# A change to a kernel

A Trainium2 kernel in raw Bass. Each change is traced through the code before it is run; then its result is given, and at the end why.

## The inputs

From the reference program:

~~~python
kernel_name = 'mk_decoder_postln_d2_seqx_r8_8bd1a4'
~~~

The reference program's inputs, by name, type and shape:

~~~text
x: float32 [2, 512, 128]
ctx_1024: float32 [2, 77, 128]
L0_attn_w_attn: float32 [384, 128]
L0_attn_b_attn: float32 [384]
L0_attn_w_proj: float32 [128, 128]
L0_attn_b_proj: float32 [128]
L0_xattn_Wq: float32 [128, 128]
L0_xattn_Wk: float32 [128, 128]
L0_xattn_Wv: float32 [128, 128]
L0_xattn_Wo: float32 [128, 128]
L0_xattn_lambda_param: float32 []
L0_xattn_ln1_g: float32 [128]
L0_xattn_ln1_b: float32 [128]
L0_xattn_ln2_g: float32 [128]
L0_xattn_ln2_b: float32 [128]
L0_xattn_ffn_w1: float32 [128, 512]
L0_xattn_ffn_b1: float32 [512]
L0_xattn_ffn_w2: float32 [512, 128]
L0_xattn_ffn_b2: float32 [128]
L0_ffn_Wr: float32 [128, 8]
L0_ffn_br: float32 [8]
L0_ffn_W1: float32 [8, 128, 128]
L0_ffn_b1: float32 [8, 128]
L0_ffn_W2: float32 [8, 128, 128]
L0_ffn_b2: float32 [8, 128]
L1_attn_time_decay: float32 [128]
L1_attn_time_first: float32 [128]
L1_attn_time_mix_k: float32 [1, 1, 128]
L1_attn_time_mix_v: float32 [1, 1, 128]
L1_attn_time_mix_r: float32 [1, 1, 128]
L1_attn_Wk: float32 [128, 128]
L1_attn_Wv: float32 [128, 128]
L1_attn_Wr: float32 [128, 128]
L1_attn_Wo: float32 [128, 128]
L1_xattn_Wq: float32 [128, 128]
L1_xattn_bq: float32 [128]
L1_xattn_Wk: float32 [128, 128]
L1_xattn_bk: float32 [128]
L1_xattn_Wv: float32 [128, 128]
L1_xattn_bv: float32 [128]
L1_xattn_Wo: float32 [128, 128]
L1_xattn_bo: float32 [128]
L1_ffn_w1_w: float32 [512, 128]
L1_ffn_w1_s: float32 [512]
L1_ffn_w2_w: float32 [512, 128]
L1_ffn_w2_s: float32 [512]
L1_ffn_h1_w: float32 [512, 512]
L1_ffn_h1_s: float32 [512]
L1_ffn_h2_w: float32 [512, 512]
L1_ffn_h2_s: float32 [512]
L1_ffn_w3_w: float32 [128, 512]
L1_ffn_w3_s: float32 [128]
~~~

## The kernel

This version passes the check below. Parts that the changes do not touch are left out, as marked.

~~~python
from contextlib import ExitStack
import concourse.bass as bass
from concourse import mybir
F32 = mybir.dt.float32
BF16 = mybir.dt.bfloat16
U32 = mybir.dt.uint32
ALU = mybir.AluOpType
ACT = mybir.ActivationFunctionType
AX = mybir.AxisListType
P = 128
NB = 2
T = 512
TT = T // P
NKEY = 77
NE = 8
TOPK = 2
NF = 4
EPS = 1e-5
VW = 32
H0, D0 = 16, 8
HX = (8, 16)
DX = (16, 8)
QPART = (0, 0, 1, 1, 0, 2)
KPART = (0, 1, 0, 1, 2, 0)
NS = len(QPART)
AUG0 = NS * D0
AUGX = (NS * DX[0], 64)
ONES = 1.0 + 0x3F80 / 2.0 ** 23
G = 4
NG0 = H0 // G
FIRST = {"q": 1, "val": 1, "split": 3, "stack": 16 * NS, "msc": TT * HX[0] // G, "mx": TT * HX[0] // G, "mt": 1,
         "mval": 1, "msplit": 3, "maug": 48, "sc": HX[0], "exp": HX[0], "pv": HX[0] // G,
         "den": HX[0] // G, "div": HX[0] // G, "out": 1}
LN_EXP = "natural_log_exp_and_others"
SCORE_BANKS = ((0, 1, 2, 6), (5, 6))
RING_BANKS = ((4, 5), (4,))
OUT_BANKS = ((3, 7), (7, 7))
NEG = -1e38
MAX_UNITS = [(0, 0, 4), (1, 0, 2), (1, 2, 2)] + [(i, h, 1) for i in (2, 3) for h in range(G)]
NM = len(MAX_UNITS)
EXP_UNITS = [[(h, 0, 0)] for h in range(G)] + [[(h, 3, 0), (h, 1, 128)] for h in range(G)] \
    + [[(0, 2, 0), (1, 2, 256)], [(2, 2, 0), (3, 2, 256)]]
NX = len(EXP_UNITS)
DIAGONALS = [(T, 1)] * G + [(P, 2)] * G + [(256, 2)] * 2
VALUE_UNITS = {"values0": range(0, 4), "values1": range(4, 8), "values2": range(8, 10)}
NPROB = 8
LAG = 1.95
PACE = (13.0, 17.0)
CAUSAL = ("max", "rowmax", "score", "values0", "values1", "values2", "denominator", "divide", "project")
def causal_items():
    items = []
    for n in range(NB * NG0):
        items += [(n + j / NM, "max", n, j) for j in range(NM)]
        items.append((n + 1 + 1.5 / NM, "rowmax", n, 0))
        parts = [("score", n, 0), ("score", n, 1), ("values1", n - 1, 0), ("score", n, 2), ("score", n, 3),
                 ("values2", n - 1, 0), ("score", n, 4), ("denominator", n - 1, 0), ("score", n, 5),
                 ("score", n, 6), ("divide", n - 1, 0), ("values0", n, 0), ("score", n, 7), ("score", n, 8),
                 ("score", n, 9)]
        items += [(n + LAG + k / len(parts), *part) for k, part in enumerate(parts) if part[1] >= 0]
    last = NB * NG0 - 1
    items += [(last + LAG + 1, "values1", last, 0), (last + LAG + 1.05, "values2", last, 0)]
    items += [(last + LAG + 1.1, "denominator", last, 0), (last + LAG + 1.12, "divide", last, 0)]
    for b in range(NB):
        items.append((PROJECT[b], "project", b, 0))
    return [(us(at), *i) for at, *i in sorted(items, key=lambda i: i[0])]
PROJECT = (NG0 + LAG + 0.95, 2 * NG0 + LAG + 1.25)
def us(groups):
    return PACE[0] * min(groups, PROJECT[0]) + PACE[1] * max(0, groups - PROJECT[0])
def later_steps():
    def norm(n):
        return [((f"norm_mean{n}",), 2.0), ((f"norm_var{n}",), 3.2)]
    def cross(L):
        groups = HX[L] // G
        out = [((f"cross_query{L}",), 11.0)]
        out += [((f"cross_max{L}", i, g), 0.5) for i in range(TT) for g in range(groups)]
        out += [((f"cross_rowmax{L}",), 7.0)]
        for g in range(groups + 1):
            if g < groups:
                out += [((f"cross_score{L}", G * g + k), 0.6) for k in (0, 1)]
            if g:
                out.append(((f"cross_values{L}", g - 1), 0.8))
            if g < groups:
                out += [((f"cross_score{L}", G * g + k), 0.6) for k in (2, 3)]
            if g:
                out += [((f"cross_den{L}", g - 1), 0.4), ((f"cross_div{L}", g - 1), 0.4)]
        return out + [((f"cross_out{L}",), 4.0)]
    chain = norm(0) + cross(0) + norm(1) + [(("ffn_up",), 3.5), (("ffn_down",), 4.5)] + norm(2) + norm(3)
    chain += [(("route",), 3.5), (("expert_up",), 3.0), (("expert_down",), 3.0)] + norm(4)
    chain += [(("mix_in",), 7.0), (("mix_scan",), 7.0), (("mix_divide",), 2.0), (("mix_out",), 2.0)] + norm(5)
    chain += cross(1) + norm(6) + [((step, j), 1.8) for step in ("gate",) for j in range(NF)]
    chain += [((step, j, k), 0.86) for step in ("hidden1", "hidden2") for j in range(NF) for k in range(NF)]
    chain += [(("down",), 4.5)] + norm(7)
    timed = []
    for b in range(NB):
        at = us(PROJECT[b]) + 1.5
        for (step, *args), takes in chain:
            timed.append((at, b, (step, b, *args)))
            at += takes
    return timed
def order():
    parts = [(at, 0, (kind, n, j, "", n // NG0 if kind != "project" else n, ())) for at, kind, n, j in causal_items()]
    parts += [(at, 1, ("", 0, 0, step, b, tuple(args))) for at, b, (step, _, *args) in later_steps()]
    return [part for _, _, part in sorted(parts, key=lambda p: p[:2])]
def decoder(nc, dram, out):
    ctx = ExitStack()
    with ctx:
        def sb(name, shape, dt=F32):
            return ctx.enter_context(nc.sbuf_tensor(name, shape, dt))
        def sem(name):
            return ctx.enter_context(nc.semaphore(name))
        def sems(name):
            return [sem(f"{name}_{b}") for b in range(NB)]
        w = {}
        for name, (shape, _) in LOADS.items():
# ... lines 115 to 121 left out
        col = {name: w["cols"][:, i:i + n] for name, i, n in COLS}
        def pair(name, shape, dt=F32):
            return [sb(f"{name}{b}", shape, dt) for b in range(NB)]
        xs = pair("xs", [P, T + 1])
        qe = pair("qe", [P, T])
# ... lines 127 to 134 left out
        vx = [sb(f"vx{L}", [NKEY, NB, HX[L], VW]) for L in range(2)]
        v0 = sb("v0", [P, NB, TT, H0, VW])
        probs = sb("probs", [P, NPROB, T])
        mx = pair("mx", [P, TT * H0])
# ... lines 139 to 147 left out
        route = pair("route", [1, 16])
# ... lines 149 to 152 left out
        scratch = [kstack[b][:, :, :].rearrange("p h t -> p (h t)").bitcast(F32).rearrange("p (j t) -> p j t", t=T)
                   for b in range(NB)]
        w4 = [wide[b][:, :].rearrange("p (j t) -> p j t", t=T) for b in range(NB)]
# ... lines 156 to 158 left out
        def state(b):
            return xs[b][:, 1:T + 1]
        def split_tiles(area, n):
            parts = area[:, 2 * n:2 * n + 3 * n // 2].bitcast(BF16).rearrange("p (i t) -> p i t", i=3)
            return area[:, 0:n], area[:, n:2 * n], parts
# ... lines 164 to 168 left out
        psum = ctx.enter_context(nc.psum_tensor("psum", [P, 8, 512], F32))
        def bank(i):
            return psum[:, i, :]
        def den_tile(b, g):
            return (rstd, sq)[g % 2][b][:, :]
        def cross_probs(L, b, h):
            free = [scratch[b][:, G + i, :] for i in range(G)] + [w4[b][:, 2, :], w4[b][:, 3, :]] \
                + [work[b][:, 0:T], work[b][:, T:2 * T]]
            at = free[h] if L == 0 else scratch[b][:, h % (2 * G), :]
            return at[0:NKEY, :]
        def own(b, i):
            return psum[:, 4 * b + i, :]
        s_load = {name: sem("load_" + name) for name in LOAD_GROUPS}
        def loaded(engine, name):
            group = next(g for g, names in LOAD_GROUPS.items() if name in names)
            n = len(LOAD_GROUPS[group]) if group != "x" else NB
            engine.wait_ge(s_load[group], 16 * n)
# ... lines 186 to 209 left out
        s_exp = sem("exp_done")
# ... lines 211 to 214 left out
        s_div = sem("divided")
        s_proj = sems("projected")
        s_wh = sem("load_wh")
        s_z, s_cent, s_sq, s_var, s_rstd, s_aff, s_x = (
            sems(n) for n in ("residual", "centered", "squared", "variance", "rstd", "gained", "state"))
# ... lines 220 to 225 left out
        s_up, s_relu, s_down = (sems(n) for n in ("ffn_up", "ffn_relu", "ffn_down"))
# ... lines 227 to 231 left out
        s_ga, s_gs, s_gb, s_gh, s_h1, s_g1, s_h2, s_g2, s_dn = (
            sems(n) for n in ("gate_a", "gate_silu", "gate_b", "gated", "hid1", "gelu1", "hid2", "gelu2", "down"))
        s_store = sem("stored")
        course = order()
        users = {i: [] for i in range(8)}
        ring = [part[0:3] for part in course if part[0] in ("max", "rowmax", "project")]
        for kind, n, j, _, b, _ in course:
            if kind == "score":
                users[SCORE_BANKS[b][(NX * n + j) % len(SCORE_BANKS[b])]].append((kind, n, j))
            if (kind, n, j) in ring:
                users[RING_BANKS[b][ring.index((kind, n, j)) % len(RING_BANKS[b])]].append((kind, n, j))
        def item_bank(kind, n, j=0):
            return bank(next(i for i in users if (kind, n, j) in users[i]))
        def out_bank(n):
            return OUT_BANKS[n // NG0][n % 2]
        block = ctx.enter_context(nc.Block())
        @block.sync
        def _(sp):
            def load(name):
                group = next(g for g, names in LOAD_GROUPS.items() if name in names)
                sp.dma_start(w[name][:], dram[name]).then_inc(s_load[group], 16)
# ... lines 253 to 261 left out
            def stack(dst, parts, which, d, done, split, n, value, m):
                for part in range(3):
                    if part == 0:
                        sp.wait_ge(value, m)
                    else:
                        sp.wait_ge(split, n + part + 1)
                    for s in range(NS):
                        if which[s] == part:
                            sp.dma_start(dst[d * s:d * (s + 1)], parts[:, part, :]).then_inc(done, 16)
# ... lines 271 to 277 left out
                    stack(kstack[b], k_split[b][2], KPART, D0, s_stack[u], s_qk_split, 3 * u, s_qk_val, u + 1)
                else:
                    stack(qstack[b], q_split[b][2], QPART, D0, s_stack[u], s_qk_split, 3 * u, s_qk_val, u + 1)
            for kind, n, j, step, b, at in course:
                if kind == "rowmax":
                    if n == 1:
                        for L in range(2):
# ... lines 285 to 315 left out
        def _(pe):
# ... lines 317 to 342 left out
            def turn(kind, n, j=0):
                i = next(i for i in users if (kind, n, j) in users[i])
                at = users[i].index((kind, n, j))
                if at > 0:
                    kind, n, j = users[i][at - 1]
                    if kind == "max":
                        pe.wait_ge(s_mx, NM * n + j + 1)
                    if kind == "rowmax":
                        pe.wait_ge(s_mval, n + 1)
                    if kind == "score":
                        pe.wait_ge(s_exp, NX * n + j + 1)
                    if kind == "project":
                        pe.wait_ge(s_z[n], 1)
                return bank(i)
            for kind, n, j, step, b, at in course:
                g = n % NG0
                if kind == "max":
                    i, h0, nh = MAX_UNITS[j]
# ... lines 361 to 373 left out
                if kind == "rowmax":
                    o = turn(kind, n)
                    pe.wait_ge(s_mx, NM * (n + 1))
                    pe.transpose(o[0:G * TT, 0:P], mx[n % 2][:, 0:G * TT], ident).then_inc(s_mt, 1)
                if kind == "score":
                    v = NX * n + j
                    if j == 0:
                        pe.wait_ge(s_maug, 48 * (n + 1))
                    o = turn(kind, n, j)
                    if v < len(SCORE_BANKS[0]):
                        pe.wait_ge(s_kx_val, 2)
                        pe.wait_ge(s_qk_val, 4)
                        pe.wait_ge(s_v0_out, 2)
# ... lines 387 to 393 left out
                if kind in VALUE_UNITS:
# ... lines 395 to 399 left out
                    for k, h, u, c in sorted(blocks):
                        width = T - P * k
                        mm = pe.matmul(psum[VW * h:VW * (h + 1), out_bank(n), P * k:T], v0[:, b, k, G * g + h, :],
                                       probs[:, (NX * n + u) % NPROB, c:c + width], start=k == 0, stop=k == 2,
                                       skip_group_check=True, tile_position=(0, VW * h))
                    mm.then_inc(s_pv, len(units))
                if kind == "project":
                    if b == 0:
                        loaded(pe, "o0")
                    pe.wait_ge(s_div, NG0 * (b + 1))
                    o = turn(kind, n)
                    for k in range(NG0):
                        mm = pe.matmul(o, w["o0"][:, P * k:P * (k + 1)], w4[b][:, k, :],
                                       start=k == 0, stop=k == NG0 - 1)
                    mm.then_inc(s_proj[b], 1)
                if step.startswith("norm_mean"):
                    pe.wait_ge(s_z[b], int(step[-1]) + 1)
                    pe.matmul(own(b, 0), center, z[b][:, :], start=True, stop=True).then_inc(s_cent[b], 1)
                if step.startswith("norm_var"):
                    pe.wait_ge(s_sq[b], int(step[-1]) + 1)
                    pe.matmul(own(b, 1), mean, sq[b][:, :], start=True, stop=True).then_inc(s_var[b], 1)
                for L in range(2):
# ... lines 422 to 427 left out
                    if step == f"cross_max{L}":
                        i, g = at
                        u = i * (HX[L] // G) + g
                        if u == 0:
                            pe.wait_ge(x_stack[b], L * FIRST["stack"] + 16 * NS)
                            pe.wait_ge(s_kx_stack, 2 * 16 * NS)
                        if u >= 4:
                            pe.wait_ge(x_mx[b], L * FIRST["mx"] + u - 3)
                        for k in range(G):
                            h = G * g + k
                            mm = pe.matmul(own(b, u % 4)[:, NKEY * k:NKEY * (k + 1)], q[:, h, P * i:P * (i + 1)],
                                           kx[L][:, h, NKEY * b:NKEY * (b + 1)], start=True, stop=True)
                        mm.then_inc(x_msc[b], 1)
                    if step == f"cross_rowmax{L}":
                        n = TT * HX[L]
                        pe.wait_ge(x_mx[b], L * FIRST["mx"] + TT * HX[L] // G)
                        pe.transpose(own(b, 2)[0:n, 0:P], xmx[b][:, 0:n], ident).then_inc(x_mt[b], 1)
                    if step == f"cross_score{L}":
# ... lines 446 to 448 left out
                        if h >= 2:
                            pe.wait_ge(x_exp[b], L * FIRST["exp"] + h - 1)
                        pe.matmul(own(b, h % 2)[0:NKEY, :], kx[L][:, h, NKEY * b:NKEY * (b + 1)], q[:, h, :],
                                  start=True, stop=True).then_inc(x_sc[b], 1)
                    if step == f"cross_values{L}":
                        g, = at
                        pe.wait_ge(x_exp[b], L * FIRST["exp"] + G * (g + 1))
                        if g >= 2:
                            pe.wait_ge(x_div[b], L * FIRST["div"] + g - 1)
                        for k in range(G):
                            h = G * g + k
                            mm = pe.matmul(own(b, 2 + g % 2)[VW * k:VW * (k + 1), :], vx[L][:, b, h, :],
                                           cross_probs(L, b, h), start=True, stop=True, skip_group_check=True,
                                           tile_position=(0, VW * k))
                        mm.then_inc(x_pv[b], 1)
                    if step == f"cross_out{L}":
                        ng = HX[L] // G
                        loaded(pe, "xo")
                        pe.wait_ge(x_div[b], L * FIRST["div"] + ng)
                        for k in range(ng):
                            c = P * (2 * L + k)
                            mm = pe.matmul(own(b, 0), w["xo"][:, c:c + P], w4[b][:, k, :],
                                           start=k == 0, stop=k == ng - 1)
                        mm.then_inc(x_out[b], 1)
                if step == "ffn_up":
                    loaded(pe, "ffn")
                    pe.wait_ge(s_x[b], 2)
                    for j in range(NF):
                        pe.matmul(own(b, j), w["ffn"][:, P * j:P * (j + 1)], qe[b][:, :],
                                  start=True, stop=True).then_inc(s_up[b], 1)
                if step == "ffn_down":
                    for j in range(NF):
                        pe.wait_ge(s_relu[b], max(j + 1, 1))
                        mm = pe.matmul(own(b, 0), w["ffn"][:, P * (NF + j):P * (NF + j + 1)], w4[b][:, j, :],
                                       start=j == 0, stop=j == NF - 1)
                    mm.then_inc(s_down[b], 1)
                if step == "route":
                    loaded(pe, "route")
# ... lines 487 to 506 left out
                            .then_inc(s_rk[b], 1)
                if step == "mix_out":
                    pe.wait_ge(s_rscan[b], MIX_DVE)
                    pe.matmul(own(b, 3), w["mix"][:, 3 * P:4 * P], scratch[b][:, 7, :],
                              start=True, stop=True).then_inc(s_rout[b], 1)
                if step == "gate":
                    loaded(pe, "gate")
                    pe.wait_ge(s_x[b], 6)
                    j, = at
                    if j >= 2:
                        pe.wait_ge(s_gs[b], j - 1)
                    pe.matmul(own(b, 2 * j % 4), w["gate"][:, P * j:P * (j + 1)], state(b),
                              start=True, stop=True).then_inc(s_ga[b], 1)
# ... lines 520 to 540 left out
        def _(act):
            def value_and_first(src, dst, first, bias, scale=1.0):
                if bias is None:
                    act.activation(dst, src, ACT.Copy, scale=scale)
                    return act.activation(first, src, ACT.Copy, scale=scale)
                act.activation(dst, src, ACT.Identity, bias=bias)
                return act.activation(first, src, ACT.Identity, bias=bias)
            def reciprocal(tile, chain, done):
                act.activation(tile, tile, ACT.Ln).then_inc(chain, 1)
                act.wait_ge(chain, done + 1)
                act.activation(tile, tile, ACT.Exp, scale=-1.0).then_inc(chain, 1)
            held = [None]
            def tables(name):
                if held[0] != name:
                    act.preload_act_table_set(name)
                    held[0] = name
# ... lines 557 to 565 left out
            for L in range(2):
                act.wait_ge(s_kx, 2)
                value, _, parts = kx_split[L]
                value_and_first(psum[:, 6, 256 * L:256 * L + NB * NKEY], value, parts[:, 0, :],
                                None if L == 0 else col["xbk"]).then_inc(s_kx_val, 1)
            for kind, n, j, step, b, at in course:
                if kind == "rowmax":
                    act.wait_ge(s_mt, n + 1)
                    if n >= 2:
# ... lines 575 to 603 left out
                for L in range(2):
# ... lines 605 to 621 left out
                    if step == f"cross_den{L}":
                        g, = at
                        act.wait_ge(x_den[b], L * FIRST["den"] + g + 1)
                        reciprocal(den_tile(b, g), x_rec[b], 2 * (L * FIRST["den"] + g))
                if step == "ffn_up":
                    for j in range(NF):
                        act.wait_ge(s_up[b], j + 1)
                        act.activation(w4[b][:, j, :], own(b, j), ACT.Relu, bias=col["ffn_b1"][:, j:j + 1]) \
                            .then_inc(s_relu[b], 1)
                if step == "expert_up":
                    tables("gelu_and_others")
                    for k in range(TOPK):
                        act.wait_ge(s_eup[b], k + 1)
                        act.activation(w4[b][:, k, :], own(b, k), ACT.Gelu,
                                       bias=work[b][:, MOE * k + 2 * P:MOE * k + 2 * P + 1]).then_inc(s_egelu[b], 1)
                if step == "mix_in":
                    for i in range(3):
# ... lines 639 to 672 left out
        def _(dve):
            def split_rest(value, rest, parts, chain, done):
                dve.tensor_tensor(rest, value, parts[:, 0, :], ALU.subtract).then_inc(chain, 1)
                dve.wait_ge(chain, done + 1)
                dve.tensor_copy(parts[:, 1, :], rest).then_inc(chain, 1)
                dve.wait_ge(chain, done + 2)
                dve.tensor_tensor(parts[:, 2, :], rest, parts[:, 1, :], ALU.subtract).then_inc(chain, 1)
# ... lines 680 to 699 left out
            dve.wait_ge(s_param, 2)
            dve.tensor_scalar(keep[:, 2:3], keep[:, 0:1], -1.0, 1.0, ALU.mult, ALU.add).then_inc(s_param, 1)
            dve.tensor_scalar(decay[:, 1:2], decay[:, 0:1], -1.0, None, ALU.mult).then_inc(s_param, 1)
            dve.tensor_scalar(omm[:, :], col["mix"], -1.0, 1.0, ALU.mult, ALU.add).then_inc(s_param, 1)
            for b in range(NB):
                dve.memset(xs[b][:, 0:1], 0.0).then_inc(s_param, 1)
            for kind, n, j, step, b, at in course:
                g = n % NG0
                if kind == "max":
                    i, h0, nh = MAX_UNITS[j]
# ... lines 710 to 731 left out
                if kind == "denominator":
                    dve.wait_ge(s_pv, NX * (n + 1))
                    dve.stream_shuffle(den_tile(b, n), bank(out_bank(n)), [D0] * VW).then_inc(s_den, 1)
                if kind == "divide":
                    dve.wait_ge(s_rec, 2 * (n + 1))
                    dve.tensor_tensor(w4[b][:, g, :], bank(out_bank(n)), den_tile(b, n), ALU.mult) \
                        .then_inc(s_div, 1)
                if kind == "project":
                    dve.wait_ge(s_proj[b], 1)
                    dve.scalar_tensor_tensor(out=z[b][:, :], in0=item_bank(kind, n), scalar=col["bo"], in1=state(b),
                                             op0=ALU.add, op1=ALU.add).then_inc(s_z[b], 1)
                if step.startswith("norm_var"):
                    n = int(step[-1])
# ... lines 745 to 760 left out
                for L in range(2):
                    if step == f"cross_query{L}":
                        dve.wait_ge(x_val[b], L * FIRST["val"] + 1)
                        split_rest(*q_split[b], x_split[b], L * FIRST["split"])
                    if step == f"cross_max{L}":
                        i, g = at
                        u = i * (HX[L] // G) + g
                        dve.wait_ge(x_msc[b], L * FIRST["msc"] + u + 1)
                        src = own(b, u % 4)[:, 0:G * NKEY].rearrange("p (h k) -> p h k", h=G)
                        dve.tensor_reduce(xmx[b][:, TT * G * g + i:TT * (G * (g + 1) - 1) + i + 1:TT], src, AX.X, ALU.max) \
                            .then_inc(x_mx[b], 1)
                    if step == f"cross_rowmax{L}":
                        n = TT * HX[L]
                        dve.wait_ge(x_mval[b], L * FIRST["mval"] + 1)
                        split_rest(xmt[b][0:n, 0, :], xmt[b][0:n, 1, :], xmp[b][0:n], x_msplit[b], L * FIRST["msplit"])
                    if step == f"cross_den{L}":
                        g, = at
                        dve.wait_ge(x_pv[b], L * FIRST["pv"] + g + 1)
                        dve.stream_shuffle(den_tile(b, g), own(b, 2 + g % 2), [DX[L]] * VW).then_inc(x_den[b], 1)
                    if step == f"cross_div{L}":
                        g, = at
                        dve.wait_ge(x_rec[b], 2 * (L * FIRST["den"] + g + 1))
                        if L == 0:
                            dve.scalar_tensor_tensor(out=w4[b][:, g, :], in0=own(b, 2 + g % 2),
                                                     scalar=keep[:, 2:3], in1=den_tile(b, g),
                                                     op0=ALU.mult, op1=ALU.mult).then_inc(x_div[b], 1)
                        else:
                            dve.tensor_tensor(w4[b][:, g, :], own(b, 2 + g % 2), den_tile(b, g), ALU.mult) \
                                .then_inc(x_div[b], 1)
                    if step == f"cross_out{L}":
                        dve.wait_ge(x_out[b], L * FIRST["out"] + 1)
                        if L == 0:
                            dve.tensor_tensor(z[b][:, :], own(b, 0), state(b), ALU.add).then_inc(s_z[b], 1)
                        else:
                            dve.scalar_tensor_tensor(out=z[b][:, :], in0=own(b, 0), scalar=col["xbo"],
                                                     in1=state(b), op0=ALU.add, op1=ALU.add).then_inc(s_z[b], 1)
                if step == "ffn_down":
                    dve.wait_ge(s_down[b], 1)
                    dve.scalar_tensor_tensor(out=z[b][:, :], in0=own(b, 0), scalar=col["ffn_b2"],
                                             in1=qe[b][:, :], op0=ALU.add, op1=ALU.add).then_inc(s_z[b], 1)
                if step == "route":
                    r = route[b]
                    dve.wait_ge(s_rt[b], 1)
                    dve.tensor_tensor(r[:, 0:NE], own(b, 2)[0:1, 0:NE], w["route"][0:1, NE:2 * NE], ALU.add) \
# ... lines 805 to 853 left out
                if step == "mix_divide":
                    s = scratch[b]
                    dve.wait_ge(s_rexp[b], 4)
                    dve.wait_ge(s_rscan[b], 13)
                    dve.tensor_tensor(s[:, 7, :], s[:, 0, :], s[:, 2, :], ALU.mult).then_inc(s_rscan[b], 1)
                if step == "mix_out":
                    dve.wait_ge(s_rout[b], 1)
                    dve.tensor_tensor(z[b][:, :], own(b, 3), state(b), ALU.add).then_inc(s_z[b], 1)
                if step == "gate":
                    j, = at
                    dve.wait_ge(s_gb[b], j + 1)
# ... lines 865 to 873 left out
        def _(pool):
            def fill(stack, first, end, value):
                return pool.memset(stack[first:end, :, :].rearrange("p h t -> p (h t)").bitcast(F32), value)
# ... lines 877 to 903 left out
                last = pool.memset(vx[L][:, :, :, DX[L]:DX[L] + 1], 1.0)
            last.then_inc(s_zero, 1)
            pool.wait_ge(s_zero, 12)
            for kind, n, j, step, b, at in course:
                if kind == "score":
                    v = NX * n + j
                    pool.wait_ge(s_exp, v + 1)
                    apart, m = DIAGONALS[j]
                    view = probs[:, v % NPROB, 0:apart * m].rearrange("p (m s) -> p m s", s=apart)[:, :, 0:P]
# ... lines 913 to 920 left out
                        pool.tensor_scalar(wmix[i][:, 0, :], wi, col["mix"][:, i:i + 1], None, ALU.mult) \
# ... lines 922 to 952 left out
MIX_DVE = 14
MOE = 2 * P + 2
def carried(area):
    return [area[:, (T + 1) * i:(T + 1) * (i + 1)] for i in range(3)]
_COLS = [("bq", 1), ("bk", 1), ("bo", 1), ("ln1_g", 1), ("ln1_b", 1), ("ln2_g", 1), ("ln2_b", 1), ("ffn_b1", NF),
# ... lines 958 to 963 left out
NCOL = _at
LOADS = {
# ... lines 966 to 971 left out
LOAD_GROUPS = {"x": ["x"], "qk": ["qk"], "cols": ["cols"], "const": ["const"],
# ... lines 973 to 977 left out
    def by_feature(a, heads):
        return a.reshape(*a.shape[:-1], heads, -1).swapaxes(-1, -2).reshape(a.shape)
    def column(a, n=1):
        return np.broadcast_to(a, (P,)).reshape(P, 1) if a.ndim == 0 else a.reshape(n, P).T
    def padded(wo, d):
        g = wo.reshape(-1, G, d, P)
        out = np.zeros((g.shape[0], G, VW, P), np.float32)
        out[:, :, :d] = g
        return out.reshape(-1, P, P).transpose(1, 0, 2).reshape(P, -1)
    def in_rows(a):
        return a.reshape(-1, P, a.shape[-1]).transpose(1, 0, 2).reshape(P, -1)
# ... lines 989 to 1013 left out
    mix = np.stack([i[f"L1_attn_time_mix_{k}"].reshape(P) for k in "kvr"], 1)
# ... lines 1015 to 1030 left out
def kernel(**inputs):
# ... lines 1032 to 1036 left out
    for name, a in laid_out(inputs).items():
        a = np.ascontiguousarray(a)
        arrays[f"in_{name}"] = a
        dram[name] = nc.dram_tensor(f"in_{name}", a.shape, mybir.dt.from_np(a.dtype), kind="ExternalInput").ap()
    out = nc.dram_tensor("out", [P, NB * T], F32, kind="ExternalOutput").ap()
# ... lines 1042 to 1045 left out
~~~

## The check

Each version is built for the chip and then run in the instruction-level simulator with its race detector on. The run must end, and the outputs must be finite and agree with the reference within bounds. A version can fail by a data race, a semaphore race, a deadlock, NaN or inf, wrong values, a read of memory that it has not written, or a refusal by the build. The simulator fills memory that was never written with NaN and refuses most reads of bytes that still belong to an earlier tile. The race detector takes semaphore waits and drains, with what follows from them, as order. Queue order serves between TensorE's matmuls and transposes, except in the row-tile case below; on another engine it does not order a compute instruction's write after an earlier compute instruction's read, whatever the distance. It also counts as data races, when nothing orders them, two engines on one PSUM bank and 32-partition quadrant, reads included; two matmuls from different row tiles of one tiling mode into one bank and quadrant; and two Pool instructions in which different Q7 cores both read or both write the same 16 partitions, the cores being counted from each operand's start partition. A wait on an engine's compute instruction covers its earlier compute instructions. Most reads of SBUF or PSUM bytes last written under another tensor's name are refused, padding included.

## Change 1, to the kernel above

~~~diff
--- before.py
+++ after.py
@@ -32,9 +32,10 @@
          "mval": 1, "msplit": 3, "maug": 48, "sc": HX[0], "exp": HX[0], "pv": HX[0] // G,
          "den": HX[0] // G, "div": HX[0] // G, "out": 1}
 LN_EXP = "natural_log_exp_and_others"
-SCORE_BANKS = ((0, 1, 2, 6), (5, 6))
-RING_BANKS = ((4, 5), (4,))
+SCORE_BANKS = ((0, 1, 2, 6), (3, 6))
+RING_BANKS = ((4, 5), (4, 5))
 OUT_BANKS = ((3, 7), (7, 7))
+OWN_BANKS = (3, 4)
 NEG = -1e38
 MAX_UNITS = [(0, 0, 4), (1, 0, 2), (1, 2, 2)] + [(i, h, 1) for i in (2, 3) for h in range(G)]
 NM = len(MAX_UNITS)
@@ -45,6 +46,20 @@
 VALUE_UNITS = {"values0": range(0, 4), "values1": range(4, 8), "values2": range(8, 10)}
 NPROB = 8
 LAG = 1.95
+TAKES = {"start": (1.5, 1.5), "norm_mean": (2.0, 2.0), "norm_var": (3.2, 3.2), "cross_query": (11.0, 11.0), "cross_max": (0.5, 0.5),
+         "cross_rowmax": (7.0, 7.0), "cross_score": (0.6, 0.6), "cross_values": (0.8, 0.8), "cross_den": (0.4, 0.4), "cross_div": (0.4, 0.4),
+         "cross_out": (4.0, 4.0), "ffn_up": (3.5, 3.5), "ffn_down": (4.5, 4.5), "route": (3.5, 3.5), "expert_up": (3.0, 3.0),
+         "expert_down": (3.0, 3.0), "mix_in": (7.0, 7.0), "mix_scan": (7.0, 7.0), "mix_divide": (2.0, 2.0), "mix_out": (2.0, 2.0),
+         "gate": (1.8, 1.8), "hidden1": (0.86, 0.86), "hidden2": (0.86, 0.86), "down": (4.5, 4.5)}
+BEHIND = {"max": (0.5, 0.5, 0.5, 0.5), "rowmax": (0.5, 1.0, 0.5, 2.0), "score": (0.3, 0.5, 1.0, 0.5), "denominator": (0.7, 0.1, 0.5, 0.5),
+          "divide": (0.5, 0.5, 0.5, 0.5), "project": (0.5, 3.5, 0.5, 0.5),
+          "norm_mean": (0.9, 0.5, 0.5, 0.5), "norm_var": (0.9, 2.5, 0.5, 2.5), "cross_query": (0.9, 2.0, 0.5, 2.0), "cross_max": (0.5, 0.5, 0.5, 0.5),
+          "cross_rowmax": (0.5, 1.0, 0.5, 1.5), "cross_score": (0.3, 0.5, 0.5, 0.5), "cross_den": (0.7, 0.1, 0.5, 0.5), "cross_div": (0.5, 0.5, 0.5, 0.5),
+          "cross_out": (0.5, 2.5, 0.5, 0.5), "ffn_up": (0.9, 0.5, 0.5, 0.5), "ffn_down": (0.9, 3.4, 0.5, 0.5), "route": (0.5, 0.5, 1.5, 0.5),
+          "expert_up": (0.9, 0.5, 0.5, 0.5), "expert_down": (0.5, 1.8, 0.5, 0.5), "mix_in": (1.8, 1.8, 3.5, 0.5), "mix_scan": (0.5, 0.5, 1.0, 0.5),
+          "mix_divide": (0.5, 2.0, 0.5, 0.5), "mix_out": (0.5, 1.0, 0.5, 0.5), "gate": (0.9, 1.8, 0.5, 0.5), "hidden1": (0.9, 0.5, 0.5, 0.5),
+          "hidden2": (0.9, 0.5, 0.5, 0.5), "down": (0.5, 3.5, 0.5, 0.5)}
+ENGINES = ("tensor", "scalar", "vector", "gpsimd", "sync")
 PACE = (13.0, 17.0)
 CAUSAL = ("max", "rowmax", "score", "values0", "values1", "values2", "denominator", "divide", "project")
 def causal_items():
@@ -68,38 +83,41 @@
     return PACE[0] * min(groups, PROJECT[0]) + PACE[1] * max(0, groups - PROJECT[0])
 def later_steps():
     def norm(n):
-        return [((f"norm_mean{n}",), 2.0), ((f"norm_var{n}",), 3.2)]
+        return [(f"norm_mean{n}",), (f"norm_var{n}",)]
     def cross(L):
         groups = HX[L] // G
-        out = [((f"cross_query{L}",), 11.0)]
-        out += [((f"cross_max{L}", i, g), 0.5) for i in range(TT) for g in range(groups)]
-        out += [((f"cross_rowmax{L}",), 7.0)]
+        out = [(f"cross_query{L}",)] + [(f"cross_max{L}", i, g) for i in range(TT) for g in range(groups)]
+        out += [(f"cross_rowmax{L}",)]
         for g in range(groups + 1):
             if g < groups:
-                out += [((f"cross_score{L}", G * g + k), 0.6) for k in (0, 1)]
+                out += [(f"cross_score{L}", G * g + k) for k in (0, 1)]
             if g:
-                out.append(((f"cross_values{L}", g - 1), 0.8))
+                out.append((f"cross_values{L}", g - 1))
             if g < groups:
-                out += [((f"cross_score{L}", G * g + k), 0.6) for k in (2, 3)]
+                out += [(f"cross_score{L}", G * g + k) for k in (2, 3)]
             if g:
-                out += [((f"cross_den{L}", g - 1), 0.4), ((f"cross_div{L}", g - 1), 0.4)]
-        return out + [((f"cross_out{L}",), 4.0)]
-    chain = norm(0) + cross(0) + norm(1) + [(("ffn_up",), 3.5), (("ffn_down",), 4.5)] + norm(2) + norm(3)
-    chain += [(("route",), 3.5), (("expert_up",), 3.0), (("expert_down",), 3.0)] + norm(4)
-    chain += [(("mix_in",), 7.0), (("mix_scan",), 7.0), (("mix_divide",), 2.0), (("mix_out",), 2.0)] + norm(5)
-    chain += cross(1) + norm(6) + [((step, j), 1.8) for step in ("gate",) for j in range(NF)]
-    chain += [((step, j, k), 0.86) for step in ("hidden1", "hidden2") for j in range(NF) for k in range(NF)]
-    chain += [(("down",), 4.5)] + norm(7)
+                out += [(f"cross_den{L}", g - 1), (f"cross_div{L}", g - 1)]
+        return out + [(f"cross_out{L}",)]
+    chain = norm(0) + cross(0) + norm(1) + [("ffn_up",), ("ffn_down",)] + norm(2) + norm(3)
+    chain += [("route",), ("expert_up",), ("expert_down",)] + norm(4)
+    chain += [("mix_in",), ("mix_scan",), ("mix_divide",), ("mix_out",)] + norm(5)
+    chain += cross(1) + norm(6) + [("gate", j) for j in range(NF)]
+    chain += [(step, j, k) for step in ("hidden1", "hidden2") for j in range(NF) for k in range(NF)]
+    chain += [("down",)] + norm(7)
     timed = []
     for b in range(NB):
-        at = us(PROJECT[b]) + 1.5
-        for (step, *args), takes in chain:
+        at = us(PROJECT[b]) + TAKES["start"][b]
+        for step, *args in chain:
             timed.append((at, b, (step, b, *args)))
-            at += takes
+            at += TAKES[step if step in TAKES else step[:-1]][b]
     return timed
-def order():
-    parts = [(at, 0, (kind, n, j, "", n // NG0 if kind != "project" else n, ())) for at, kind, n, j in causal_items()]
-    parts += [(at, 1, ("", 0, 0, step, b, tuple(args))) for at, b, (step, _, *args) in later_steps()]
+def order(engine):
+    def after(step):
+        behind = BEHIND.get(step) or BEHIND.get(step[:-1], (0.5,) * 4)
+        return (0, *behind)[ENGINES.index(engine)]
+    parts = [(at + after(kind), 0, (kind, n, j, "", n // NG0 if kind != "project" else n, ()))
+             for at, kind, n, j in causal_items()]
+    parts += [(at + after(step), 1, ("", 0, 0, step, b, tuple(args))) for at, b, (step, _, *args) in later_steps()]
     return [part for _, _, part in sorted(parts, key=lambda p: p[:2])]
 def decoder(nc, dram, out):
     ctx = ExitStack()
@@ -232,7 +250,7 @@
         s_ga, s_gs, s_gb, s_gh, s_h1, s_g1, s_h2, s_g2, s_dn = (
             sems(n) for n in ("gate_a", "gate_silu", "gate_b", "gated", "hid1", "gelu1", "hid2", "gelu2", "down"))
         s_store = sem("stored")
-        course = order()
+        course = order("tensor")
         users = {i: [] for i in range(8)}
         ring = [part[0:3] for part in course if part[0] in ("max", "rowmax", "project")]
         for kind, n, j, _, b, _ in course:
@@ -278,7 +296,8 @@
                     stack(kstack[b], k_split[b][2], KPART, D0, s_stack[u], s_qk_split, 3 * u, s_qk_val, u + 1)
                 else:
                     stack(qstack[b], q_split[b][2], QPART, D0, s_stack[u], s_qk_split, 3 * u, s_qk_val, u + 1)
-            for kind, n, j, step, b, at in course:
+            for kind, n, j, step, b, at in order("sync"):
+                nb = OWN_BANKS[b]
                 if kind == "rowmax":
                     if n == 1:
                         for L in range(2):
@@ -354,7 +373,8 @@
                     if kind == "project":
                         pe.wait_ge(s_z[n], 1)
                 return bank(i)
-            for kind, n, j, step, b, at in course:
+            for kind, n, j, step, b, at in order("tensor"):
+                nb = OWN_BANKS[b]
                 g = n % NG0
                 if kind == "max":
                     i, h0, nh = MAX_UNITS[j]
@@ -380,6 +400,8 @@
                     if j == 0:
                         pe.wait_ge(s_maug, 48 * (n + 1))
                     o = turn(kind, n, j)
+                    if n == NG0 and j == 0:
+                        pe.wait_ge(s_div, n - 1)
                     if v < len(SCORE_BANKS[0]):
                         pe.wait_ge(s_kx_val, 2)
                         pe.wait_ge(s_qk_val, 4)
@@ -431,11 +453,11 @@
                         if u == 0:
                             pe.wait_ge(x_stack[b], L * FIRST["stack"] + 16 * NS)
                             pe.wait_ge(s_kx_stack, 2 * 16 * NS)
-                        if u >= 4:
-                            pe.wait_ge(x_mx[b], L * FIRST["mx"] + u - 3)
+                        if u >= nb:
+                            pe.wait_ge(x_mx[b], L * FIRST["mx"] + u - nb + 1)
                         for k in range(G):
                             h = G * g + k
-                            mm = pe.matmul(own(b, u % 4)[:, NKEY * k:NKEY * (k + 1)], q[:, h, P * i:P * (i + 1)],
+                            mm = pe.matmul(own(b, u % nb)[:, NKEY * k:NKEY * (k + 1)], q[:, h, P * i:P * (i + 1)],
                                            kx[L][:, h, NKEY * b:NKEY * (b + 1)], start=True, stop=True)
                         mm.then_inc(x_msc[b], 1)
                     if step == f"cross_rowmax{L}":
@@ -453,11 +475,11 @@
                     if step == f"cross_values{L}":
                         g, = at
                         pe.wait_ge(x_exp[b], L * FIRST["exp"] + G * (g + 1))
-                        if g >= 2:
-                            pe.wait_ge(x_div[b], L * FIRST["div"] + g - 1)
+                        if g >= nb - 2:
+                            pe.wait_ge(x_div[b], L * FIRST["div"] + g - nb + 3)
                         for k in range(G):
                             h = G * g + k
-                            mm = pe.matmul(own(b, 2 + g % 2)[VW * k:VW * (k + 1), :], vx[L][:, b, h, :],
+                            mm = pe.matmul(own(b, 2 + g % (nb - 2))[VW * k:VW * (k + 1), :], vx[L][:, b, h, :],
                                            cross_probs(L, b, h), start=True, stop=True, skip_group_check=True,
                                            tile_position=(0, VW * k))
                         mm.then_inc(x_pv[b], 1)
@@ -474,12 +496,14 @@
                     loaded(pe, "ffn")
                     pe.wait_ge(s_x[b], 2)
                     for j in range(NF):
-                        pe.matmul(own(b, j), w["ffn"][:, P * j:P * (j + 1)], qe[b][:, :],
+                        if j >= nb:
+                            pe.wait_ge(s_relu[b], j - nb + 1)
+                        pe.matmul(own(b, j % nb), w["ffn"][:, P * j:P * (j + 1)], qe[b][:, :],
                                   start=True, stop=True).then_inc(s_up[b], 1)
                 if step == "ffn_down":
                     for j in range(NF):
-                        pe.wait_ge(s_relu[b], max(j + 1, 1))
-                        mm = pe.matmul(own(b, 0), w["ffn"][:, P * (NF + j):P * (NF + j + 1)], w4[b][:, j, :],
+                        pe.wait_ge(s_relu[b], max(j + 1, 2))
+                        mm = pe.matmul(own(b, 1), w["ffn"][:, P * (NF + j):P * (NF + j + 1)], w4[b][:, j, :],
                                        start=j == 0, stop=j == NF - 1)
                     mm.then_inc(s_down[b], 1)
                 if step == "route":
@@ -507,12 +531,14 @@
                             .then_inc(s_rk[b], 1)
                 if step == "mix_out":
                     pe.wait_ge(s_rscan[b], MIX_DVE)
-                    pe.matmul(own(b, 3), w["mix"][:, 3 * P:4 * P], scratch[b][:, 7, :],
+                    pe.matmul(own(b, 0), w["mix"][:, 3 * P:4 * P], scratch[b][:, 7, :],
                               start=True, stop=True).then_inc(s_rout[b], 1)
                 if step == "gate":
                     loaded(pe, "gate")
                     pe.wait_ge(s_x[b], 6)
                     j, = at
+                    if b == 0 and j == 0:
+                        pe.wait_ge(s_exp, NX * NB * NG0)
                     if j >= 2:
                         pe.wait_ge(s_gs[b], j - 1)
                     pe.matmul(own(b, 2 * j % 4), w["gate"][:, P * j:P * (j + 1)], state(b),
@@ -568,7 +594,8 @@
                 value, _, parts = kx_split[L]
                 value_and_first(psum[:, 6, 256 * L:256 * L + NB * NKEY], value, parts[:, 0, :],
                                 None if L == 0 else col["xbk"]).then_inc(s_kx_val, 1)
-            for kind, n, j, step, b, at in course:
+            for kind, n, j, step, b, at in order("scalar"):
+                nb = OWN_BANKS[b]
                 if kind == "rowmax":
                     act.wait_ge(s_mt, n + 1)
                     if n >= 2:
@@ -626,7 +653,7 @@
                 if step == "ffn_up":
                     for j in range(NF):
                         act.wait_ge(s_up[b], j + 1)
-                        act.activation(w4[b][:, j, :], own(b, j), ACT.Relu, bias=col["ffn_b1"][:, j:j + 1]) \
+                        act.activation(w4[b][:, j, :], own(b, j % nb), ACT.Relu, bias=col["ffn_b1"][:, j:j + 1]) \
                             .then_inc(s_relu[b], 1)
                 if step == "expert_up":
                     tables("gelu_and_others")
@@ -703,7 +730,8 @@
             dve.tensor_scalar(omm[:, :], col["mix"], -1.0, 1.0, ALU.mult, ALU.add).then_inc(s_param, 1)
             for b in range(NB):
                 dve.memset(xs[b][:, 0:1], 0.0).then_inc(s_param, 1)
-            for kind, n, j, step, b, at in course:
+            for kind, n, j, step, b, at in order("vector"):
+                nb = OWN_BANKS[b]
                 g = n % NG0
                 if kind == "max":
                     i, h0, nh = MAX_UNITS[j]
@@ -766,7 +794,7 @@
                         i, g = at
                         u = i * (HX[L] // G) + g
                         dve.wait_ge(x_msc[b], L * FIRST["msc"] + u + 1)
-                        src = own(b, u % 4)[:, 0:G * NKEY].rearrange("p (h k) -> p h k", h=G)
+                        src = own(b, u % nb)[:, 0:G * NKEY].rearrange("p (h k) -> p h k", h=G)
                         dve.tensor_reduce(xmx[b][:, TT * G * g + i:TT * (G * (g + 1) - 1) + i + 1:TT], src, AX.X, ALU.max) \
                             .then_inc(x_mx[b], 1)
                     if step == f"cross_rowmax{L}":
@@ -776,16 +804,16 @@
                     if step == f"cross_den{L}":
                         g, = at
                         dve.wait_ge(x_pv[b], L * FIRST["pv"] + g + 1)
-                        dve.stream_shuffle(den_tile(b, g), own(b, 2 + g % 2), [DX[L]] * VW).then_inc(x_den[b], 1)
+                        dve.stream_shuffle(den_tile(b, g), own(b, 2 + g % (nb - 2)), [DX[L]] * VW).then_inc(x_den[b], 1)
                     if step == f"cross_div{L}":
                         g, = at
                         dve.wait_ge(x_rec[b], 2 * (L * FIRST["den"] + g + 1))
                         if L == 0:
-                            dve.scalar_tensor_tensor(out=w4[b][:, g, :], in0=own(b, 2 + g % 2),
+                            dve.scalar_tensor_tensor(out=w4[b][:, g, :], in0=own(b, 2 + g % (nb - 2)),
                                                      scalar=keep[:, 2:3], in1=den_tile(b, g),
                                                      op0=ALU.mult, op1=ALU.mult).then_inc(x_div[b], 1)
                         else:
-                            dve.tensor_tensor(w4[b][:, g, :], own(b, 2 + g % 2), den_tile(b, g), ALU.mult) \
+                            dve.tensor_tensor(w4[b][:, g, :], own(b, 2 + g % (nb - 2)), den_tile(b, g), ALU.mult) \
                                 .then_inc(x_div[b], 1)
                     if step == f"cross_out{L}":
                         dve.wait_ge(x_out[b], L * FIRST["out"] + 1)
@@ -796,7 +824,7 @@
                                                      in1=state(b), op0=ALU.add, op1=ALU.add).then_inc(s_z[b], 1)
                 if step == "ffn_down":
                     dve.wait_ge(s_down[b], 1)
-                    dve.scalar_tensor_tensor(out=z[b][:, :], in0=own(b, 0), scalar=col["ffn_b2"],
+                    dve.scalar_tensor_tensor(out=z[b][:, :], in0=own(b, 1), scalar=col["ffn_b2"],
                                              in1=qe[b][:, :], op0=ALU.add, op1=ALU.add).then_inc(s_z[b], 1)
                 if step == "route":
                     r = route[b]
@@ -858,7 +886,7 @@
                     dve.tensor_tensor(s[:, 7, :], s[:, 0, :], s[:, 2, :], ALU.mult).then_inc(s_rscan[b], 1)
                 if step == "mix_out":
                     dve.wait_ge(s_rout[b], 1)
-                    dve.tensor_tensor(z[b][:, :], own(b, 3), state(b), ALU.add).then_inc(s_z[b], 1)
+                    dve.tensor_tensor(z[b][:, :], own(b, 0), state(b), ALU.add).then_inc(s_z[b], 1)
                 if step == "gate":
                     j, = at
                     dve.wait_ge(s_gb[b], j + 1)
@@ -904,7 +932,8 @@
                 last = pool.memset(vx[L][:, :, :, DX[L]:DX[L] + 1], 1.0)
             last.then_inc(s_zero, 1)
             pool.wait_ge(s_zero, 12)
-            for kind, n, j, step, b, at in course:
+            for kind, n, j, step, b, at in order("gpsimd"):
+                nb = OWN_BANKS[b]
                 if kind == "score":
                     v = NX * n + j
                     pool.wait_ge(s_exp, v + 1)
~~~

### Trace

1. Diff, in order.
- Constants: `SCORE_BANKS[1]` goes from (5, 6) to (3, 6) and `RING_BANKS[1]` from (4,) to (4, 5). `OWN_BANKS = (3, 4)` is new.
- `TAKES`, `BEHIND` and `ENGINES` are new. `later_steps` takes its durations from `TAKES`. `order(engine)` adds a delay per engine and per step before sorting.
- Bank users are computed from `order("tensor")`. The sync, tensor, scalar, vector and gpsimd loops each walk their own order.
- PE score: new wait on `s_div` at n == NG0, j == 0.
- `cross_max` and `cross_values` on PE, with the matching DVE readers, use moduli `nb` and `nb - 2`. The waits on `x_mx` and `x_div` follow.
- `ffn_up` uses `j % nb` with a wait on `s_relu`, and `ffn_down` moves to own bank 1.
- `mix_out` moves from own bank 3 to own bank 0. Gate for b = 0 waits on all of `s_exp`.

2. Bank 3. Batch 0 uses it as output bank for n = 0 and 2 (`OUT_BANKS[0]`), and batch 1 now uses it for scores. The first such score is n = 4, j = 0, v = 40, and 40 % 2 = 0 gives bank 3. Can it overwrite group 2's output before it is divided? `users[3]` has no earlier entry, so `turn` does not wait. The new line `pe.wait_ge(s_div, n - 1)` waits for 3 divides, groups 0, 1 and 2. That closes it. Bank 6 goes from v = 39 to v = 41, and `turn` waits for `s_exp` 40.

3. Bank 3 under batch 0's later steps. With nb = 3 the printed steps before gate use own banks 0 to 2. Gate b = 0, j = 0 waits for `s_exp` >= 10 * 2 * 4 = 80, all scores read, before the gate and hidden steps can use bank 3. The banks of `cross_query`, `expert_up` and `mix_in` are partly left out.

4. `cross_max`, nb = 3. u = 0, 1, 2 take banks 0, 1, 2. u = 3 takes bank 0 again and waits for the base L * `FIRST["mx"]` plus 3 - 3 + 1 = 1 reduce, that of u = 0. For L = 0 there are 4 * 2 = 8 units; u = 7 in bank 1 waits for 5 reduces, u = 4's included. With nb = 4 the wait is u - 3, as before. The base `FIRST["mx"]` is 4 * 8 // 4 = 8, which is L = 0's count. Writer and reader both use `u % nb`.

5. `cross_values`, nb = 3. 2 + g % 1 is always bank 2. g = 1 waits for `x_div` base + 1, the divide of g = 0. For L = 1, g = 3 waits for base + 3. At nb = 4, g = 2 waits for base + 1, the previous rule. The in-engine chain has values(g-1), then den and div of g-1, before values(g), so this wait has no cycle by itself.

6. `ffn_up`, nb = 3. j = 3 writes bank 0 after `s_relu` >= 1, relu 0 having read it. `ffn_down` writes bank 1 after `s_relu` >= 2, relu 1 having read it; later trips wait for 3 and 4. DVE reads own bank 1 after `s_down`. With nb = 4 the waits of `ffn_down` and DVE are the same, and `ffn_up` takes banks 0 to 3 without a wait on `s_relu`. Closed.

7. `mix_out` into own bank 0. PE waits for `s_rscan` >= 14. The 14th is the `mix_divide` product (13 waited for, plus one), and DVE had waited for `s_rexp` >= 4 there. ScalarE reads ahead of the fourth increment and DVE reads ahead of the product are covered. Reads in the omitted lines that might follow cannot be judged.

8. Now the per-engine orders. In the version before, every engine walked one sequence. Can the new sequences contradict each other? `(0, *behind)[ENGINES.index(engine)]` gives tensor 0, scalar `behind[0]`, vector `behind[1]`, gpsimd `behind[2]`, sync `behind[3]`. So for vector: max 0.5, rowmax 1.0, score 0.5, denominator 0.1, divide 0.5, project 3.5.

9. The project of batch 0. `PROJECT[0]` = 4 + 1.95 + 0.95 = 6.9, and us(6.9) = 13 * 6.9 = 89.7. On PE the project stands at 89.7. On DVE it stands at 89.7 + 3.5 = 93.2. The first later step of batch 0, `norm_mean0`, has at = 89.7 + 1.5 = 91.2, and on PE it stands there.

10. What else falls around these times? `max` of n = 7 (n runs 0 to 7) has items at 7 + j / 11. For j = 0, us(7) = 89.7 + 17 * 0.1 = 91.4. On PE it stands at 91.4, after `norm_mean0` at 91.2. On DVE it stands at 91.9, before the project at 93.2. j = 1 lies at 91.4 + 17/11 = 92.95 on PE and 93.45 on DVE, after the project. So one inverted item suffices to be examined: max (7, 0).

11. The waits. PE at `norm_mean0`: `pe.wait_ge(s_z[b], int(step[-1]) + 1)`, that is `s_z[0]` >= 1. The only producer of the first count is DVE's `if kind == "project"` with `.then_inc(s_z[b], 1)`; the other increments of `s_z[0]` in print come from steps later in batch 0's chain. PE cannot pass to max (7, 0) until it comes.

12. DVE at max (7, 0). The body of its branch is left out after `i, h0, nh = MAX_UNITS[j]`. Its role is visible: `turn` makes PE wait on `s_mx` at NM * n + j + 1 before reusing a max unit's bank, and `cross_max` shows the same pair of matmul and reduce. The reduce for (7, 0) consumes the matmul that PE issues in that course item, so in a correct kernel DVE must wait for it. PE issues that matmul only after `norm_mean0`.

13. Is there an escape? DVE runs its stream in order, and the Trainium skill's PSUM page calls the VectorE queue strict FIFO, so the project at 93.2 cannot overtake the reduce at 91.9. PE's sequencer likewise stops at its own wait. No third engine raises `s_z[0]`. The result is a cycle: PE in `norm_mean0` needs DVE's project; DVE's project is behind max (7, 0); max (7, 0) needs PE's matmul behind `norm_mean0`. It does not depend on timing.

14. Does the project of batch 1 show the same? us(9.2) = 89.7 + 17 * 2.3 = 128.8, and no max item remains then; the cycle of batch 0 comes first anyway.

15. Weighing. The bank moves in steps 2 to 7 are closed where printed. The delay of 3.5 on the vector engine for `project`, against a start of 1.5 for `norm_mean0` on PE, makes the two instruction streams wait on each other on every schedule. No race or wrong value is found in the printed code ahead of it. The forecast is a deadlock around batch 0's projection, with PE waiting on `s_z[0]` and DVE on the max matmul of group 7.

Verdict before the run: it deadlocks (chance of passing: 5 in 100).

### Result

The version deadlocked.

~~~text
DeadlockException: Deadlock detected!
simulate(): machine quiescent with 66 timeline(s) still parked — deadlock:
  core 0 I-154: parked on SemWait { wait: SyncWait { sync_type: semaphore, id: 132, ant_name: Some("rowmax_split"), wait_mode: sem_ge_imm, wait_value: Some(21), wait_reg: None }, receive_overhead_ns: 0 }
  core 0 I-1935: parked on SemWait { wait: SyncWait { sync_type: semaphore, id: 134, ant_name: Some("exp_scores"), wait_mode: sem_ge_imm, wait_value: Some(52), wait_reg: None }, receive_overhead_ns: 4 }
  core 0 I-2723: parked on SemWait { wait: SyncWait { sync_type: semaphore, id: 128, ant_name: Some("max_scores"), wait_mode: sem_ge_imm, wait_value: Some(78), wait_reg: None }, receive_overhead_ns: 7 }
[cut]
~~~

## Trying a fix

Steps 9 to 13 found it: `max_scores` >= 78 is max (7, 0), 11 * 7 + 1. PE's `s_z` wait falls in the cut part. `project` needs a vector delay below 1.5; a later start alone would leave `turn` at max (7, 0) waiting for the same `s_z`.

~~~diff
--- before.py
+++ after.py
@@ -53,5 +53,5 @@
          "gate": (1.8, 1.8), "hidden1": (0.86, 0.86), "hidden2": (0.86, 0.86), "down": (4.5, 4.5)}
 BEHIND = {"max": (0.5, 0.5, 0.5, 0.5), "rowmax": (0.5, 1.0, 0.5, 2.0), "score": (0.3, 0.5, 1.0, 0.5), "denominator": (0.7, 0.1, 0.5, 0.5),
-          "divide": (0.5, 0.5, 0.5, 0.5), "project": (0.5, 3.5, 0.5, 0.5),
+          "divide": (0.5, 0.5, 0.5, 0.5), "project": (0.5, 1.0, 0.5, 0.5),
           "norm_mean": (0.9, 0.5, 0.5, 0.5), "norm_var": (0.9, 2.5, 0.5, 2.5), "cross_query": (0.9, 2.0, 0.5, 2.0), "cross_max": (0.5, 0.5, 0.5, 0.5),
           "cross_rowmax": (0.5, 1.0, 0.5, 1.5), "cross_score": (0.3, 0.5, 0.5, 0.5), "cross_den": (0.7, 0.1, 0.5, 0.5), "cross_div": (0.5, 0.5, 0.5, 0.5),
~~~

DVE's project of batch 0 moves to 90.7, after max (6, 10) at 90.36 and ahead of `norm_mean0` at 91.2 and max (7, 0) on PE at 91.4. Batch 1 shares the entry. In `ffn_up` at 135.6 PE waits for a relu placed at 136.5, but no score falls between. The remaining risk is a similar wait inside the left-out `mix_in`, or a bank race that the deadlock hid. A pass is more likely than not. Chance of passing: 74 in 100.

The patched version passed the check.

The pass confirms that placing DVE's project ahead of max (7, 0) cures the deadlock; it was not run on a chip. "below 1.5" is too strict: any delay under 2.2 comes before 91.9. The remark on `turn` guesses at the left-out max branch, and "90.36" is 90.35. The messages shown report only DVE's side of the cycle; that PE's `s_z` wait falls in the cut part is inferred from the code. Given up is 2.5 of DVE's delay. `ffn_up` at nb = 3 still depends on where the scores fall.

## Why change 1 failed

Rule, from the code: each engine walks its own sorted order, so those orders must not contradict the semaphore waits. In the kernel before change 1, one shared `course` protected these lines. A chip would hang too (not run): the Trainium skill's page on debugging hangs names unsatisfiable semaphore waits as a cause.

The trace in hindsight. The forecast was right, by the real cause. Steps 9 to 13 decided it: 89.7, 91.2, 91.4, 91.9 and 93.2 all recount.

Step 14 is false: "us(9.2) = 89.7 + 17 * 2.3 = 128.8". `PROJECT[1]` is 8 + 1.95 + 1.25 = 11.2, so us(11.2) = 89.7 + 17 * 4.3 = 162.8. That no max item remains there still holds.

Step 12 rested on the left-out DVE max branch; the parked wait on `max_scores` supports it. The trace did not look at the ring bank that project and max (7, 0) share, where `turn` likely waits for the same project. The patched version's pass settles steps 2 to 7, for the simulator only.

To carry over. When one shared instruction order becomes per-engine orders with delays, compare the positions of each producer and waiter on both engines, bank-reuse waits included: a consumer delayed on one engine must not fall behind an item whose producer stands, directly or through other engines, behind a wait for that consumer.
